# A change to a kernel

A Trainium2 kernel in raw Bass. Each change is traced through the code before it is run; then its result is given, and at the end why.

## The inputs

From the reference program:

~~~python
kernel_name = 'mk_decoder_postln_d1_seqx_r4_2d93b8'
~~~

The reference program's inputs, by name, type and shape:

~~~text
x: float32 [4, 1024, 256]
ctx_1024: float32 [4, 64, 256]
mask_1x1xSxS2_bk1: bool [1, 1, 1024, 64]
L0_attn_Wq: float32 [256, 256]
L0_attn_bq: float32 [256]
L0_attn_Wk: float32 [256, 256]
L0_attn_bk: float32 [256]
L0_attn_Wv: float32 [256, 256]
L0_attn_bv: float32 [256]
L0_attn_Wo: float32 [256, 256]
L0_attn_bo: float32 [256]
L0_xattn_w_q: float32 [256, 256]
L0_xattn_w_k: float32 [256, 256]
L0_xattn_w_v: float32 [256, 256]
L0_xattn_w_o: float32 [256, 256]
L0_ffn_w_gate: float32 [1024, 256]
L0_ffn_w_up: float32 [1024, 256]
L0_ffn_w_down: float32 [256, 1024]
~~~

## The kernel

This version passes the check below. Parts that the changes do not touch are left out, as marked.

~~~python
from contextlib import ExitStack
import concourse.bass as bass
from concourse import mybir
F32 = mybir.dt.float32
BF16 = mybir.dt.bfloat16
U8 = mybir.dt.uint8
ALU = mybir.AluOpType
ACT = mybir.ActivationFunctionType
AX = mybir.AxisListType
P = 128
BANK = 512
NBANK = 8
EPS = 1e-5
QMIN = 1e-5
QMAX = 127.0
# ... lines 16 to 23 stand in the diff
PACE = {"o": 1, "v": 1, "pv2": 1, "turn2": 1, "o2": 1, "score2": 2}
PACE_AT = {("yT", (1, 0)): 3, ("yT", (1, 1)): 2, ("o", 3): 0, ("o", 4): 0, ("o", 7): 0, ("v", 0): 0,
           ("x1T", (1, 0)): 2, ("x1T", (1, 1)): 2, ("score2", (4, 1)): 0, ("score2", (7, 1)): 0,
           ("y2T", (1, 0)): 2, ("y2T", (1, 1)): 2, ("o2", 7): 0, ("xqT", (1, 1)): 1, ("down", 7): 2}
# ... lines 28 to 30 left out
PRE_AT = [16, 17, 20, 22, 23, 28, 29, 29, 34, 39, 41, 43]
# ... lines 32 to 37 stand in the diff
    def at(self, b, n):
        return n if b is None else b * self.per + (self.setup + n)
class Unit:
    def __init__(self, kind, idx, taker, nbank=1, beside=False):
        self.kind, self.idx, self.taker, self.nbank, self.beside = kind, idx, taker, nbank, beside
        self.maxima, self.bank = [], None
# ... lines 44 to 47 left out
        self.units, self.made = [u for u in units if not u.beside], 0
        self.find = {(u.kind, u.idx): u for u in units}
# ... lines 50 to 64 left out
def decoder_layer(nc, x, ctx, mask, Wq, bq, Wk, bk, Wv, bv, Wo, bo, Xq, Xk, Xv, Xo, Wgate, Wup, Wdown, out):
    NB, T, C = x.shape
    TK = ctx.shape[1]
    H = 16
    D = C // H
    F = Wgate.shape[0]
    TB, CC, FC = T // P, C // P, F // P
    HG = 4
    NG = H // HG
# ... lines 74 to 89 stand in the diff
    def ctx_units():
# ... lines 91 to 137 left out
    prologue, whole, final = Plan(prologue_units()), Plan(batch_units(True)), Plan(batch_units(False))
    pv2_order = [u.idx for u in whole.units if u.kind == "pv2"]
    steps = []
    for g in range(NG):
        for c in range(QC):
            kbs = (c + 1) * BANK // P
            for kb in range(kbs):
                off = max(0, kb * P - c * BANK)
                steps.append((g, c, kb, off, kb * P >= c * BANK, kb == 0, kb == kbs - 1))
    NS = len(steps)
    SPG = NS // NG
    ends = [n for n, s in enumerate(steps) if s[6]]
    diag_count = [sum(s[4] for s in steps[:n + 1]) for n in range(NS)]
    max_units = []
    for qb in range(TB):
        w = (qb + 1) * P
        if w <= BANK:
# ... lines 155 to 162 stand in the diff
    early = list(first_maxima)
    next_work = [[early.pop(0) for _ in range(PACE_NEXT.get(n, 0))] for n in range(NS + 3)]
    for u in whole.units:
# ... lines 166 to 174 left out
    for g, c, kb, off, diag, first, last in steps:
# ... lines 176 to 193 left out
        bank, before = {}, {}
        for n, (kind, what) in enumerate(turn):
# ... lines 196 to 199 left out
        plan.side_bank, plan.side_before = bank, before
# ... lines 201 to 203 left out
    bank_turns(whole)
# ... lines 205 to 211 stand in the diff
        wq, wk, wv, wo = (sb(f"w_{n}", [P, CC, C]) for n in "qkvo")
# ... lines 213 to 219 stand in the diff
        causal = sb("causal", [P, P], BF16)
        maskT = sb("maskT", [TK, T], BF16)
        off_id = sb("off_id", [TK, HC, TK], BF16)
        pick = sb("pick", [H, H, TK], BF16)
        headmask = sb("headmask", [P, HC])
# ... lines 225 to 229 left out
        y = sb("y", [P, TB, C])
        xT = sb("xT", [P, CC, T])
        ctx_t = sb("ctx_t", [P, C])
        ctxT = sb("ctxT", [P, CC, P])
# ... lines 234 to 246 stand in the diff
        stats, mv = sb("stats", [P, TB, 6]), sb("mv", [P, TB, 2])
        veps, rstd = sb("veps", [P, TB]), sb("rstd", [P, TB])
# ... lines 249 to 255 stand in the diff
        def view(at, n, dt=F32):
# ... lines 257 to 272 stand in the diff
        xqT = view(5 * F, CT // 2, BF16).rearrange("p (c t) -> p c t", c=CC)
        raw = [xt[:].rearrange("p t c -> p (t c)"), view(0, CT), view(4 * F, CT)]
        xraw = [view(2 * F + n * CC * C, CC * C) for n in range(4)]
        mask_h = shift2T[:, 0:TB * TK]
        mask_raw = shift2T[:, TB * TK:TB * TK * 3 // 2].bitcast(U8)
        ps = st.enter_context(nc.psum_tensor("ps", [P, NBANK, BANK], F32))
# ... lines 279 to 282 left out
        def sem(name, setup=0, per=0):
            return Signal(st.enter_context(nc.semaphore(name)), setup, per)
# ... lines 285 to 287 left out
        wo_loaded = sem("wo_loaded")
# ... lines 289 to 294 stand in the diff
        wscale_ready = sem("wscale_ready")
# ... lines 296 to 301 left out
        ctx_loaded = sem("ctx_loaded", 0, 32)
# ... lines 303 to 319 stand in the diff
        mask_begun = st.enter_context(nc.semaphore("mask_begun"))
        pv_done = sem("pv_done", 0, NS)
        o_copied = sem("o_copied", 0, NG * QC)
        o_turned = sem("o_turned", 0, NG * QC)
        rden_ready = sem("rden_ready", 0, 2 * NG * QC)
        y_ready = sem("y_ready", 0, NG * QC)
        aggregate_begun = st.enter_context(nc.semaphore("aggregate_begun"))
        stats_made = sem("stats_made", 0, 3 * QC)
        stats_ready = sem("stats_ready", 0, 3 * QC)
        veps_ready = sem("veps_ready", 0, 3 * QC)
        rstd_ready = sem("rstd_ready", 0, 3 * QC)
        normed = sem("normed", 0, 3 * TB)
        dve_small = sem("dve_small", 0, 2 * QC + 2 * TB)
        x_scaled = sem("x_scaled", 0, QC)
        x_rounded = sem("x_rounded", 0, QC)
        dq_ready = sem("dq_ready", 0, QC)
# ... lines 336 to 338 left out
        stored = sem("stored", 16, 16)
# ... lines 340 to 366 stand in the diff
            for dst, src in ((bq_c, bq), (bk_c, bk)):
                sp.dma_start(dst[:], src.rearrange("(c p) -> p c", p=P),
                             allow_slow_non_contiguous=True).then_inc(kq_loaded.sem, 16)
            sp.dma_start(wv[:], Wv.rearrange("(c p) n -> p c n", p=P)).then_inc(v_loaded.sem, 16)
            sp.dma_start(bv_b[:], bv.partition_broadcast(P)).then_inc(v_loaded.sem, 16)
            for dst, src in zip(xraw, (Xq, Xk, Xv, Xo)):
                sp.dma_start(dst.rearrange("p (c n) -> p c n", c=CC),
                             src.rearrange("(c p) n -> p c n", p=P)).then_inc(xw_loaded.sem, 16)
            for r in range(2):
                sp.dma_start(ctx_t[r * TK:(r + 1) * TK, :], ctx[0]).then_inc(ctx_loaded.sem, 16)
            sp.dma_start(mask_raw.rearrange("p (t k) -> p t k", k=TK),
                         mask[0, 0].rearrange("(t p) k -> p t k", p=P)).then_inc(xw_loaded.sem, 16)
            sp.dma_start(bo_b[:], bo.partition_broadcast(P)).then_inc(wo_loaded.sem, 16)
            sp.dma_start(wo[:], Wo.rearrange("(c p) n -> p c n", p=P)).then_inc(wo_loaded.sem, 16)
# ... lines 381 to 389 stand in the diff
            sp.sem_inc(stored.sem, stored.setup)
            def batch(b, plan, following):
                if following:
                    sp.dma_start(x_next, x_v[b + 1]).then_inc(x_loaded.sem, 16)
                sp.wait_ge(stored.sem, stored.at(b, 0))
                sp.dma_start(xt[:], x_v[b]).then_inc(res_loaded.sem, 16)
# ... lines 396 to 414 stand in the diff
        @block.gpsimd
        def _(pool):
            n_const = [0]
            def made(ins):
                n_const[0] += 1
                ins.then_inc(pool_ready.sem, 1)
                pool.wait_ge(pool_ready.sem, n_const[0])
            for t in (ident, ident_h):
# ... lines 423 to 428 stand in the diff
            made(pool.memset(causal[:], 0.0))
            made(pool.affine_select(out=causal[:], in_=causal[:], compare_op=ALU.is_ge, fill=NEG, base=0,
                                    pattern=[[-1, P]], channel_multiplier=1))
            made(pool.memset(off_id[:], 0.0))
            made(pool.affine_select(out=off_id[:], in_=off_id[:], compare_op=ALU.not_equal, fill=OFF, base=0,
                                    pattern=[[0, HC], [-1, TK]], channel_multiplier=1))
# ... lines 435 to 452 stand in the diff
                        pool.sem_inc(mask_begun)
                        blk = probs[:, n % 3, :, 0:P]
                        pool.affine_select(out=blk, in_=blk, compare_op=ALU.is_ge, fill=0.0, base=0,
                                           pattern=[[0, HG], [1, P]], channel_multiplier=-1
                                           ).then_inc(probs_masked.sem, 1)
                    if 0 <= n - BIAS_AT < TB:
                        t = n - BIAS_AT
# ... lines 460 to 473 stand in the diff
                c, h = u.idx
                for i in blocks:
                    mm = pe.transpose(ps[:, u.bank, i * P:(i + 1) * P], src[:, h * TH + i, c * P:(c + 1) * P], ident[:])
# ... lines 477 to 487 left out
            def make(b, bt, plan, u, part=None):
# ... lines 489 to 613 left out
                    pe.wait_ge(act_taken.sem, act_taken.at(b, find["xqT", (CC - 1, u.idx // TH)].taken))
# ... lines 615 to 624 left out
                elif kind == "down":
                    side_free(b, plan, u)
                    pe.wait_ge(act_taken.sem, act_taken.at(b, find["hT", u.idx].taken))
# ... lines 628 to 630 left out
                if part != 0:
                    mm.then_inc(unit_ready.sem, 1)
            def side_free(b, plan, what):
                kind, before = plan.side_before[what] or (None, None)
                if kind in ("max", "early"):
                    g, i = before
                    bm = b + 1 if kind == "early" else b
                    pe.wait_ge(max_taken.sem, max_taken.at(bm, g * NM + i + 1))
                if kind in ("pre", "down"):
                    pe.wait_ge(dve_taken.sem, dve_taken.at(b, before.taken))
# ... lines 641 to 649 stand in the diff
                        pe.wait_ge(max_taken.sem, max_taken.at(bt, EARLY_MAXIMA))
                    bank = plan.side_bank[g, i]
                else:
                    bank, taken = setup_bank(n)
# ... lines 654 to 662 stand in the diff
                mm.then_inc(max_scores.sem, 1)
            def scores(b, n, pair):
                g, c, kb, off, diag, first, last = steps[n]
# ... lines 666 to 675 stand in the diff
                pe.wait_ge(probs_ready.sem, probs_ready.at(b, 2 * n + 2))
                if diag:
                    pe.wait_ge(probs_masked.sem, probs_masked.at(b, diag_count[n]))
# ... lines 679 to 685 stand in the diff
                pe.wait_ge(act_taken.sem, act_taken.at(b, 0))
                pe.wait_ge(dve_taken.sem, dve_taken.at(b, 0))
                for n in range(NS + 3):
# ... lines 689 to 692 left out
                        del work[:count]
# ... lines 694 to 700 stand in the diff
                        for u in pre_work[n] if halved else []:
# ... lines 702 to 727 left out
            for u in prologue.units:
                if u.kind == "xwT" and u.idx == 0:
                    pe.wait_ge(consts_ready.sem, 1)
# ... lines 731 to 733 left out
            pe.wait_ge(act_taken.sem, prologue.count["act"])
            pe.wait_ge(dve_taken.sem, prologue.count["dve"])
            for g, i in setup_rest:
# ... lines 737 to 743 stand in the diff
                    for g, i in u.maxima:
                        max_unit(b, b + 1, whole, g, i)
            attention(NB - 1, final)
# ... lines 747 to 749 left out
        def _(act):
            def take(b, bt, plan, u):
                act.wait_ge(unit_ready.sem, unit_ready.at(b, u.ready))
# ... lines 753 to 761 left out
                elif kind == "xwT":
                    ins = act.activation(xw[u.idx][:].rearrange("p d e -> p (d e)"), ps[:, k, :], ACT.Copy)
                elif kind == "maskT":
                    ins = act.activation(maskT[:], bank_h(k)[0:TK, :], ACT.Copy)
                elif kind == "wT":
                    n, d = u.idx
                    ins = act.activation((gateT, upT)[n][:, d, :], two_banks(k), ACT.Identity, bias=unround_c[:, 0:1])
                elif kind == "wdT":
                    ins = act.activation(downT[:, :, u.idx * P:(u.idx + 1) * P],
                                         two_banks(k).rearrange("p (f o) -> p f o", f=FC), ACT.Identity,
# ... lines 772 to 780 stand in the diff
                    p, h = u.idx
                    if h > 0:
                        act.wait_ge(unit_ready.sem, unit_ready.at(b, find["pv2", (p // 2, h - 1)].ready))
                    ins = act.activation(p2[:, p, :], ps[:, k, :], ACT.Exp)
                elif kind == "pv2":
                    n = pv2_order.index(u.idx)
                    if n >= 2:
                        act.wait_ge(unit_ready.sem, unit_ready.at(b, find["turn2", pv2_order[n - 2]].ready))
                    ins = act.activation(o_sb[:, n % 2, :], ps[:, k, :], ACT.Copy)
# ... lines 790 to 799 left out
                elif kind == "hT":
                    if u.idx >= 2:
                        act.wait_ge(unit_ready.sem, unit_ready.at(b, find["down", u.idx - 2].ready))
                    ins = act.activation(hT[:, u.idx % 2, :, :].rearrange("p f t -> p (f t)"),
                                         two_banks(k), ACT.Identity, bias=unround_c[:, 0:1])
                ins.then_inc(act_taken.sem, 1)
            def round_hidden(b, t):
                act.wait_ge(hid_scaled.sem, hid_scaled.at(b, t + 1))
                act.activation(hid[t % len(hid)], hid[t % len(hid)], ACT.Identity, bias=round_c[:, 0:1],
                               scale=qs2[:, t:t + 1]).then_inc(hid_rounded.sem, 1)
            def round_tokens(b, h):
                act.wait_ge(x_scaled.sem, x_scaled.at(b, h + 1))
                for t in range(h * TH, (h + 1) * TH):
                    ins = act.activation(xqr[:, t, :], xt[:, t, :], ACT.Identity, bias=round_c[:, 0:1], scale=qs[:, t:t + 1])
# ... lines 814 to 828 stand in the diff
                            act.activation(y[:].rearrange("p t c -> p (t c)"), raw[n], ACT.Abs, accum_out=wsum[:, n:n + 1]
# ... lines 830 to 845 left out
            def attention(b):
                for n in range(NS + 2):
                    if n < NS:
                        g, c, kb, off, diag, first, last = steps[n]
                        for pair in range(2):
                            act.wait_ge(scores_ready.sem, scores_ready.at(b, 2 * n + pair + 1))
# ... lines 852 to 856 left out
                    if n - 2 in ends:
# ... lines 858 to 861 left out
# ... lines 862 to 923 stand in the diff
            def take(b, bt, plan, u):
                dve.wait_ge(unit_ready.sem, unit_ready.at(b, u.ready))
                kind, k, find = u.kind, u.bank, plan.find
                if kind == "xT":
                    c, h = u.idx
                    ins = dve.tensor_copy(xT[:, c, h * BANK:(h + 1) * BANK], ps[:, k, :])
                elif kind == "kq":
# ... lines 931 to 941 stand in the diff
                elif kind == "k2":
                    for dst in (k2h, k2):
                        ins = dve.tensor_tensor(dst[:, u.idx, :, :], ps[:, k, 0:TK].unsqueeze(1).broadcast_to([P, HC, TK]),
                                                headmask[:].unsqueeze(2).broadcast_to([P, HC, TK]), ALU.mult)
                elif kind == "v2":
                    src = ps[:, k, 0:C].rearrange("p (n i d) -> p n i d", i=2, d=D)
                    dve.tensor_copy(v2[0:TK, :, 0, 0:D], src[0:TK, :, 0, :])
                    ins = dve.tensor_copy(v2[TK:P, :, 1, 0:D], src[TK:P, :, 1, :])
                elif kind == "wsum":
                    ins = dve.tensor_scalar(wmean[:], ps[:, k, 0:3], WCOUNT, QMIN, ALU.mult, ALU.max)
                elif kind in ("o", "o2"):
                    if kind == "o" and u.idx == 0:
                        dve.wait_ge(biased.sem, biased.at(b, TB))
                    ins = dve.tensor_tensor(xt[:, u.idx, :], ps[:, k, 0:C], xt[:, u.idx, :], ALU.add)
                elif kind == "max2":
                    t, e = u.idx
                    ins = dve.tensor_reduce(shift2[:, t, e * HC:(e + 1) * HC],
                                            ps[:, k, :].rearrange("p (h k) -> p h k", k=TK), AX.X, ALU.max, negate=True)
                elif kind == "max2T":
# ... lines 961 to 967 stand in the diff
                    dve.wait_ge(act_taken.sem, act_taken.at(b, find["gate", t].taken))
                    if t >= len(hid):
                        dve.wait_ge(unit_ready.sem, unit_ready.at(b, find["hT", t - len(hid)].ready))
                    ins = dve.scalar_tensor_tensor(hid[t % len(hid)], two_banks(k),
# ... lines 972 to 977 left out
                ins.then_inc(dve_taken.sem, 1)
            def norm_stats(b, i, h, summed):
                dve.wait_ge(dve_taken.sem, dve_taken.at(b, summed.taken))
# ... lines 981 to 1019 left out
            def take_max(b, plan, g, i):
                qb, k0, w, heads, diag = max_units[i]
                n = g * NM + i
                if plan is not prologue:
                    bank = plan.side_bank[g, i]
                else:
                    bank = setup_bank(n)[0]
                dve.wait_ge(max_scores.sem, max_scores.at(b, n + 1))
                dve.tensor_reduce(shift[:, g % 2, k0 // BANK, heads[0]:heads[-1] + 1, qb],
                                  ps[:, bank, 0:len(heads) * w].rearrange("p (h w) -> p h w", w=w),
# ... lines 1030 to 1041 stand in the diff
                        take_max(b, plan, g, i)
# ... lines 1043 to 1045 left out
                    if n - 3 in ends:
# ... lines 1047 to 1056 stand in the diff
                    at = (u.kind, u.idx)
                    if u.kind == "v" and b is None and u.idx == 0:
# ... lines 1059 to 1061 left out
                        dve.tensor_copy(mask_h, mask_raw).then_inc(mask_ready.sem, 1)
# ... lines 1063 to 1071 stand in the diff
                    if at == ("o", TH - 1):
                        norm_stats(b, 0, 0, u)
                    if at == ("o", TH + 1):
# ... lines 1075 to 1099 left out
            def weight_means(u):
                dve.wait_ge(dve_taken.sem, u.taken)
                dve.tensor_scalar(wdq[:], wmean[:], 1.0 / QMAX, None, ALU.mult)
                dve.reciprocal(wscale[:], wmean[:]).then_inc(wscale_ready.sem, 1)
            def ternary(n):
                dve.wait_ge(tern_rounded.sem, n + 1)
# ... lines 1106 to 1116 stand in the diff
            attention(NB - 1, final)
            units(NB - 1, None, final)
            norm_apply(NB - 1, 2, 1)
# ... lines 1120 to 1137 left out
~~~

## The check

Each version is built for the chip and then run in the instruction-level simulator with its race detector on. The run must end, and the outputs must be finite and agree with the reference within bounds. A version can fail by a data race, a semaphore race, a deadlock, NaN or inf, wrong values, a read of memory that it has not written, or a refusal by the build. The simulator fills memory that was never written with NaN and refuses most reads of bytes that still belong to an earlier tile.

## Change 1, to the kernel above

~~~diff
--- before.py
+++ after.py
@@ -16,8 +16,6 @@
 ROUND = 1.5 * 2.0 ** 23
 NEG = -1e30
 OFF = -2.0 ** 100
-Q_PART = [0, 0, 1, 1, 0, 2]
-K_PART = [0, 1, 0, 1, 2, 0]
 MAX_BANK = 6
 EARLY_MAXIMA = 82
 PACE_NEXT = {42: 1, 44: 1, 46: 1, 47: 1, 48: 2, 49: 2, 50: 2}
@@ -32,6 +30,7 @@
 PACE_SETUP = {"maskT": 12, "wsum": 8, "wT": 2, "wdT": 2}
 SETUP_MAX_BANKS = 4
 BIAS_AT = 16
+HALVES_AT = [31, 45]
 class Signal:
     def __init__(self, sem, setup, per):
         self.sem, self.setup, self.per = sem, setup, per
@@ -74,16 +73,21 @@
     HC = P // D
     QC = T // BANK
     TH = BANK // P
-    KR = len(Q_PART) * D
-    SH = KR
+    RT = 32
+    NR = P // RT
+    QSLOTS = 3
     DV = 32
     SCALE = float(D) ** -0.5
     WCOUNT = 1.0 / (F * C)
-    SLOTS = 4
-    assert P % D == 0 and T % BANK == 0 and 2 * TK == P and SH % 32 == 0 and C == 2 * P
+    assert P % D == 0 and T % BANK == 0 and 2 * TK == P and RT == 2 * D and NR == HG and C == 2 * P
     pieces = [(t, e, h) for e in range(CC) for t in range(2) for h in range(QC)]
     NP = len(pieces)
-    assert NP == CC * SLOTS
+    PPE = NP // CC
+    def heads_of(g):
+        e, s = g // 2, g % 2
+        return [e * HC + 2 * r + s for r in range(NR)]
+    def slot(b, e):
+        return (b * CC + e) % QSLOTS
     def projected(beside):
         return ([Unit("xT", (c, h), "dve" if beside else "act", beside=beside) for h in range(QC) for c in range(CC)]
                 + [Unit("kq", n, "dve", beside=beside) for n in range(NP)])
@@ -155,8 +159,8 @@
             n = 1 if BANK // w == 3 else BANK // w
             max_units += [(qb, 0, w, list(range(h, min(h + n, HG))), True) for h in range(0, HG, n)]
         else:
-            for h in range(HG):
-                max_units += [(qb, 0, BANK, [h], False), (qb, BANK, w - BANK, [h], True)]
+            max_units += [(qb, 0, BANK, [h], False) for h in range(HG)]
+            max_units += [(qb, BANK, w - BANK, [h], True) for h in range(HG)]
     NM = len(max_units)
     stream = [(g, i) for g in range(NG) for i in range(NM)]
     first_maxima, late = stream[:EARLY_MAXIMA], stream[EARLY_MAXIMA:]
@@ -205,7 +209,6 @@
     bank_turns(final)
     x_v = x.rearrange("b (t p) c -> b p t c", p=P)
     out_v = out.rearrange("b (t p) c -> b p t c", p=P)
-    scratch = nc.dram_tensor("parts_dram", [2, 3, C, T], BF16).ap()
     with ExitStack() as st:
         def sb(name, shape, dt=F32):
             return st.enter_context(nc.sbuf_tensor(name, shape, dt))
@@ -213,7 +216,10 @@
         xw = [sb(f"xw_{n}", [P, CC, C]) for n in "qkvo"]
         gateT, upT = sb("gateT", [P, CC, F], BF16), sb("upT", [P, CC, F], BF16)
         downT = sb("downT", [P, FC, C], BF16)
-        bq_c, bk_c, bqs_c = sb("bq_c", [P, CC]), sb("bk_c", [P, CC]), sb("bqs_c", [P, CC])
+        bq_c, bk_c = sb("bq_c", [P, CC]), sb("bk_c", [P, CC])
+        side_mask, side_one = sb("side_mask", [P, 2]), sb("side_one", [P, 2])
+        q_scale = sb("q_scale", [P, 2])
+        k_bias, q_bias = sb("k_bias", [P, 2, CC]), sb("q_bias", [P, 2, CC])
         bv_b, bo_b = sb("bv_b", [P, C]), sb("bo_b", [P, C])
         ident, ident_h = sb("ident", [P, P]), sb("ident_h", [P, P], BF16)
         ones = sb("ones", [P, P])
@@ -234,13 +240,14 @@
         k2 = sb("k2", [P, CC, HC, TK])
         k2h = sb("k2h", [P, CC, HC, TK], BF16)
         v2 = sb("v2", [P, H // 2, 2, DV])
-        q_stack, k_stack = sb("q_stack", [P, H, T], BF16), sb("k_stack", [P, H, T], BF16)
+        qm, km = sb("qm", [P, QSLOTS, 2, T]), sb("km", [P, QSLOTS, 2, T])
+        qh, kh = sb("qh", [P, CC, 2, T], BF16), sb("kh", [P, CC, 2, T], BF16)
         v_aug = sb("v_aug", [P, TB, H, DV])
         probs = sb("probs", [P, 3, HG, BANK])
         o_sb = sb("o_sb", [P, 2, BANK])
         shift = sb("shift", [P, 2, 2, HG, TB])
-        shift_h = sb("shift_h", [P, HG * TB], BF16)
-        shiftT = sb("shiftT", [P, HG * TB], BF16)
+        shift_m = sb("shift_m", [P, HG * TB])
+        shiftT = sb("shiftT", [P, HG * TB])
         rden = sb("rden", [P, 2, HG * HG])
         shift2 = sb("shift2", [P, TB, H], BF16)
         shift2T = sb("shift2T", [P, T], BF16)
@@ -249,7 +256,6 @@
         amax, qs = sb("amax", [P, TB]), sb("qs", [P, TB])
         dq_g, dq_u = sb("dq_g", [P, TB]), sb("dq_u", [P, TB])
         amax2, qs2, dq_d = sb("amax2", [P, TB]), sb("qs2", [P, TB]), sb("dq_d", [P, TB])
-        some_parts = sb("some_parts", [P, 2, 3, BANK], BF16)
         region = sb("region", [P, 2 * CC * T])
         CT = CC * T
         probs_f = probs[:].rearrange("p s h q -> p (s h q)")
@@ -257,16 +263,11 @@
             v = probs_f[:, at:at + n]
             return v.bitcast(dt) if dt != F32 else v
         x_next = region[:, 0:CT].rearrange("p (t c) -> p t c", t=TB)
-        full = region[:, CT:CT + 2 * BANK].rearrange("p (n q) -> p n q", n=2)
-        rests = region[:, CT + 2 * BANK:CT + 4 * BANK].rearrange("p (n q) -> p n q", n=2)
-        part_n = 3 * BANK // 2
-        parts = [some_parts[:, n, :, :] for n in range(2)]
-        parts += [region[:, n * part_n:(n + 1) * part_n].bitcast(BF16).rearrange("p (i q) -> p i q", i=3) for n in range(2)]
         turned = region[:, CT:2 * CT].rearrange("p (c t) -> p c t", c=CC)
         q2T = region[:, 0:CT].rearrange("p (c t) -> p c t", c=CC)
         q2h = view(4 * F, CT // 2, BF16).rearrange("p (c t) -> p c t", c=CC)
         p2 = probs[:, 0:2, :, :].rearrange("p s h q -> p (s h) q")
-        xqr = q_stack[:, H // 2:H, :].rearrange("p h t -> p (h t)")[:, 0:2 * CT].bitcast(F32).rearrange("p (t c) -> p t c", t=TB)
+        xqr = y
         gated = region[:, 0:2 * F].rearrange("p (n f) -> p n f", n=2)
         hid = [region[:, CT + n * F:CT + (n + 1) * F] for n in range(2)] + [view(2 * F, F)]
         hT = view(3 * F, F, BF16).rearrange("p (n f t) -> p n f t", n=2, f=FC)
@@ -289,6 +290,7 @@
         ffn_loaded = sem("ffn_loaded")
         pool_ready = sem("pool_ready")
         consts_ready = sem("consts_ready")
+        mask_made = sem("mask_made")
         bias_scaled = sem("bias_scaled")
         mask_ready = sem("mask_ready")
         wsum_ready = sem("wsum_ready")
@@ -303,17 +305,12 @@
         unit_ready = sem("unit_ready", prologue.made, whole.made)
         act_taken = sem("act_taken", prologue.count["act"], whole.count["act"])
         dve_taken = sem("dve_taken", prologue.count["dve"], whole.count["dve"])
-        high_ready = sem("high_ready", 0, NP)
-        rest_ready = sem("rest_ready", 0, NP)
-        mid_ready = sem("mid_ready", 0, NP)
-        low_ready = sem("low_ready", 0, NP)
-        part_stored = [sem(f"part_stored{n}", 0, 16 * NP // SLOTS) for n in range(SLOTS)]
-        stack_loaded = [sem(f"stack_loaded{e}", 0, 16 * 2 * len(Q_PART)) for e in range(CC)]
+        halves_ready = sem("halves_ready", 0, 4 * CC)
         max_scores = sem("max_scores", 0, NM * NG)
         max_taken = sem("max_taken", 0, NM * NG)
         shift_ready = sem("shift_ready", 0, NG)
         shift_turned = sem("shift_turned", 0, NG)
-        shift_loaded = sem("shift_loaded", 0, 16 * HG * NG)
+        shift_loaded = sem("shift_loaded", 0, 16 * HG * HG * NG)
         scores_ready = sem("scores_ready", 0, 2 * NS)
         probs_ready = sem("probs_ready", 0, 2 * NS)
         probs_masked = sem("probs_masked", 0, diag_count[-1])
@@ -340,27 +337,15 @@
         block = st.enter_context(nc.Block())
         @block.sync
         def _(sp):
-            def store_parts(bt, e):
-                for n, (t, e_n, h) in enumerate(pieces):
-                    if e_n == e:
-                        sp.wait_ge(low_ready.sem, low_ready.at(bt, n + 1))
-                        sp.dma_start(scratch[t, :, e * P:(e + 1) * P, h * BANK:(h + 1) * BANK].rearrange("i p q -> p i q"),
-                                     parts[n % SLOTS]).then_inc(part_stored[n % SLOTS].sem, 16)
-            def load_stacks(b, bt, e):
-                for m in range(SLOTS):
-                    sp.wait_ge(part_stored[m].sem, part_stored[m].at(bt, 16 * (e + 1)))
-                for t, (stack, order) in enumerate(((k_stack, K_PART), (q_stack, Q_PART))):
-                    if b is not None and t == 1 and e == CC - 1:
-                        sp.wait_ge(unit_ready.sem, unit_ready.at(b, whole.find["xqT", (CC - 1, QC - 1)].ready))
-                    for j, i in enumerate(order):
-                        sp.dma_start(stack[j * D:(j + 1) * D, e * HC:(e + 1) * HC, :],
-                                     scratch[t, i, e * P:(e + 1) * P, :].rearrange("(h d) n -> d h n", d=D)
-                                     ).then_inc(stack_loaded[e].sem, 16)
             def load_shift(bt, g):
                 sp.wait_ge(shift_turned.sem, shift_turned.at(bt, g + 1))
-                row = q_stack[SH:SH + 1, g * HG:(g + 1) * HG, :].rearrange("o h (t i q) -> o i (h t) q", i=HG, q=P // HG)
-                for i in range(HG):
-                    sp.dma_start(row[:, i], shiftT[i * 32:(i + 1) * 32, :]).then_inc(shift_loaded.sem, 16)
+                e, s = g // 2, g % 2
+                rows = qm[:, slot(bt, e), s, :].rearrange("p (t i q) -> p i t q", i=HG, q=P // HG)
+                for r in range(NR):
+                    at = RT * r + D * (1 - s)
+                    for i in range(HG):
+                        sp.dma_start(rows[at:at + 1, i], shiftT[i * 32 + r * TB:i * 32 + (r + 1) * TB, :]
+                                     ).then_inc(shift_loaded.sem, 16)
             sp.dma_start(y[:], x_v[0]).then_inc(first_loaded.sem, 16)
             for dst, src in ((wk, Wk), (wq, Wq)):
                 sp.dma_start(dst[:], src.rearrange("(c p) n -> p c n", p=P)).then_inc(kq_loaded.sem, 16)
@@ -381,9 +366,6 @@
             for dst, src in zip(raw, (Wgate, Wup, Wdown)):
                 sp.dma_start(dst.rearrange("p (c n) -> p c n", n=src.shape[1]),
                              src.rearrange("(c p) n -> p c n", p=P)).then_inc(ffn_loaded.sem, 16)
-            for e in range(CC):
-                store_parts(0, e)
-                load_stacks(None, 0, e)
             for g in range(EARLY):
                 load_shift(0, g)
             sp.wait_ge(unit_ready.sem, prologue.find["wT", (0, CC - 1)].ready)
@@ -396,19 +378,14 @@
                 for g in range(EARLY, NG):
                     load_shift(b, g)
                 if following:
-                    for e in range(CC):
-                        store_parts(b + 1, e)
-                        if e == 0:
-                            load_stacks(b, b + 1, e)
                     sp.wait_ge(unit_ready.sem, unit_ready.at(b, plan.find["yT", (0, 0)].ready))
                     for r in range(2):
                         sp.dma_start(ctx_t[r * TK:(r + 1) * TK, :], ctx[b + 1]).then_inc(ctx_loaded.sem, 16)
-                    load_stacks(b, b + 1, CC - 1)
                     for g in range(EARLY):
                         load_shift(b + 1, g)
                 sp.wait_ge(normed.sem, normed.at(b, 3 * TB))
                 sp.dma_start(out_v[b], xt[:]).then_inc(stored.sem, 16)
-            with sp.Fori(0, NB - 1) as b:
+            for b in range(NB - 1):
                 batch(b, whole, True)
             batch(NB - 1, final, False)
             sp.wait_ge(stored.sem, (NB + 1) * stored.per)
@@ -423,6 +400,12 @@
                 made(pool.memset(t[:], 0.0))
                 made(pool.affine_select(out=t[:], in_=t[:], compare_op=ALU.not_equal, fill=1.0, base=0,
                                         pattern=[[-1, P]], channel_multiplier=1))
+            made(pool.memset(headmask[:], 1.0))
+            made(pool.affine_select(out=headmask[:], in_=headmask[:], compare_op=ALU.is_ge, fill=0.0, base=0,
+                                    pattern=[[-D, HC]], channel_multiplier=1))
+            made(pool.affine_select(out=headmask[:], in_=headmask[:], compare_op=ALU.is_ge, fill=0.0, base=D - 1,
+                                    pattern=[[D, HC]], channel_multiplier=-1))
+            pool.sem_inc(mask_made.sem, 1)
             made(pool.memset(round_c[:], ROUND))
             made(pool.memset(unround_c[:], -ROUND))
             made(pool.memset(ones[:], 1.0))
@@ -435,18 +418,19 @@
             made(pool.memset(pick[:], 0.0))
             made(pool.affine_select(out=pick[:], in_=pick[:], compare_op=ALU.not_equal, fill=1.0, base=0,
                                     pattern=[[-1, H], [0, TK]], channel_multiplier=1))
-            made(pool.memset(headmask[:], 1.0))
-            made(pool.affine_select(out=headmask[:], in_=headmask[:], compare_op=ALU.is_ge, fill=0.0, base=0,
-                                    pattern=[[-D, HC]], channel_multiplier=1))
-            made(pool.affine_select(out=headmask[:], in_=headmask[:], compare_op=ALU.is_ge, fill=0.0, base=D - 1,
-                                    pattern=[[D, HC]], channel_multiplier=-1))
             made(pool.memset(half[:], -0.5))
-            made(pool.memset(k_stack[SH:SH + 1, :, :], 1.0))
             made(pool.memset(shift[:], -NEG))
             made(pool.memset(v2[:], 0.0))
             made(pool.memset(v2[0:TK, :, 0, D:DV], 1.0))
             pool.memset(v2[TK:P, :, 1, D:DV], 1.0).then_inc(consts_ready.sem, 1)
-            def batch(b):
+            def halves(b, bt, plan, e):
+                pool.wait_ge(dve_taken.sem, dve_taken.at(b, plan.find["kq", PPE * (e + 1) - 1].taken))
+                if bt > 0:
+                    pool.wait_ge(max_scores.sem, max_scores.at(bt - 1, NM * 2 * (e + 1)))
+                for s in range(2):
+                    for dst, src in ((kh, km), (qh, qm)):
+                        pool.tensor_copy(dst[:, e, s, :], src[:, slot(bt, e), s, :]).then_inc(halves_ready.sem, 1)
+            def batch(b, following):
                 for n, (g, c, kb, off, diag, first, last) in enumerate(steps):
                     if diag:
                         pool.wait_ge(probs_ready.sem, probs_ready.at(b, 2 * n + 2))
@@ -460,14 +444,19 @@
                         if t == 0:
                             pool.wait_ge(res_loaded.sem, res_loaded.at(b, 16))
                         pool.tensor_tensor(xt[:, t, :], xt[:, t, :], bo_b[:], ALU.add).then_inc(biased.sem, 1)
+                    if following and n in HALVES_AT:
+                        halves(b, b + 1, whole, HALVES_AT.index(n))
                 for i in range(3 * QC):
                     half_t = slice((i % QC) * TH, (i % QC + 1) * TH)
                     pool.wait_ge(veps_ready.sem, veps_ready.at(b, i + 1))
                     pool.tensor_tensor(rstd[:, half_t], veps[:, half_t], half[:], ALU.pow).then_inc(rstd_ready.sem, 1)
+            pool.wait_ge(consts_ready.sem, 1)
+            for e in range(CC):
+                halves(None, 0, prologue, e)
             pool.wait_ge(wo_loaded.sem, 32)
-            with pool.Fori(0, NB - 1) as b:
-                batch(b)
-            batch(NB - 1)
+            for b in range(NB - 1):
+                batch(b, True)
+            batch(NB - 1, False)
         @block.tensor
         def _(pe):
             def turn(u, src, blocks=range(TH)):
@@ -641,9 +630,9 @@
             def max_unit(b, bt, plan, g, i):
                 qb, k0, w, heads, diag = max_units[i]
                 n = g * NM + i
-                if i == 0 and g % (NG // CC) == 0:
-                    e = g * CC // NG
-                    pe.wait_ge(stack_loaded[e].sem, stack_loaded[e].at(bt, stack_loaded[e].per))
+                e, s = g // 2, g % 2
+                if i == 0 and s == 0:
+                    pe.wait_ge(halves_ready.sem, halves_ready.at(bt, 4 * (e + 1)))
                 if plan is not prologue:
                     side_free(b, plan, (g, i))
                     if (g, i) == stream[EARLY_MAXIMA]:
@@ -654,9 +643,9 @@
                     if taken:
                         pe.wait_ge(max_taken.sem, taken)
                 for j, hl in enumerate(heads):
-                    h = g * HG + hl
-                    mm = pe.matmul(ps[:, bank, j * w:(j + 1) * w], q_stack[0:KR, h, qb * P:(qb + 1) * P],
-                                   k_stack[0:KR, h, k0:k0 + w], start=True, stop=not diag)
+                    rows = slice(RT * hl, RT * (hl + 1))
+                    mm = pe.matmul(ps[:, bank, j * w:(j + 1) * w], qh[rows, e, s, qb * P:(qb + 1) * P],
+                                   kh[rows, e, s, k0:k0 + w], start=True, stop=not diag)
                     if diag:
                         mm = pe.matmul(ps[:, bank, (j + 1) * w - P:(j + 1) * w], ident_h[:], causal[:],
                                        start=False, stop=True)
@@ -666,10 +655,11 @@
                 m = 2 * n + pair
                 if m >= 2:
                     pe.wait_ge(probs_ready.sem, probs_ready.at(b, m - 1))
-                for i in range(2):
-                    h = g * HG + 2 * pair + i
-                    mm = pe.matmul(ps[:, 2 * pair + i, 0:BANK - off], k_stack[0:SH + 1, h, kb * P:(kb + 1) * P],
-                                   q_stack[0:SH + 1, h, c * BANK + off:(c + 1) * BANK], start=True, stop=True)
+                at = slot(b, g // 2)
+                for i in range(2 * pair, 2 * pair + 2):
+                    rows = slice(RT * i, RT * (i + 1))
+                    mm = pe.matmul(ps[:, i, 0:BANK - off], km[rows, at, g % 2, kb * P:(kb + 1) * P],
+                                   qm[rows, at, g % 2, c * BANK + off:(c + 1) * BANK], start=True, stop=True)
                 mm.then_inc(scores_ready.sem, 1)
             def outputs(b, n):
                 g, c, kb, off, diag, first, last = steps[n]
@@ -679,7 +669,7 @@
                 if first and g > 0:
                     pe.wait_ge(y_ready.sem, y_ready.at(b, (g - 1) * QC + c + 1))
                 for i in range(HG):
-                    mm = pe.matmul(ps[DV * i:DV * (i + 1), 4 + c, off:BANK], v_aug[:, kb, g * HG + i, :],
+                    mm = pe.matmul(ps[DV * i:DV * (i + 1), 4 + c, off:BANK], v_aug[:, kb, heads_of(g)[i], :],
                                    probs[:, n % 3, i, 0:BANK - off], start=first, stop=last)
                 mm.then_inc(pv_done.sem, 1)
             def attention(b, plan):
@@ -694,7 +684,7 @@
                     if n < NS:
                         if n % SPG == 0:
                             g = n // SPG
-                            pe.wait_ge(shift_loaded.sem, shift_loaded.at(b, 16 * HG * (g + 1)))
+                            pe.wait_ge(shift_loaded.sem, shift_loaded.at(b, 16 * HG * HG * (g + 1)))
                         some(1)
                         scores(b, n, 0)
                         halved = plan.beside and not max_work[n] and not next_work[n]
@@ -737,7 +727,7 @@
                 max_unit(None, 0, prologue, g, i)
             pe.wait_ge(max_taken.sem, EARLY_MAXIMA)
             pe.wait_ge(wo_loaded.sem, 32)
-            with pe.Fori(0, NB - 1) as b:
+            for b in range(NB - 1):
                 attention(b, whole)
                 for u in whole.units:
                     make(b, b + 1, whole, u)
@@ -772,9 +762,6 @@
                                          bias=unround_c[:, 0:1])
                 elif kind == "q2":
                     e, h = u.idx
-                    if bt is not None and u.idx == (0, 0):
-                        for sig in part_stored:
-                            act.wait_ge(sig.sem, sig.at(bt, sig.per))
                     for dst in (q2h, q2T):
                         ins = act.activation(dst[:, e, h * BANK:(h + 1) * BANK], ps[:, k, :], ACT.Copy, scale=SCALE)
                 elif kind == "score2":
@@ -814,15 +801,6 @@
                 ins.then_inc(x_rounded.sem, 1)
             def units(b, bt, plan):
                 for u in plan.units:
-                    if u.kind == "kq":
-                        n = u.idx
-                        if n >= SLOTS:
-                            act.wait_ge(part_stored[n % SLOTS].sem, 16 * (n // SLOTS))
-                        act.wait_ge(dve_taken.sem, u.taken)
-                        act.activation(parts[n % SLOTS][:, 0, :], full[:, n % 2, :], ACT.Copy).then_inc(high_ready.sem, 1)
-                        for m in range(max(0, n - 1), n if n < NP - 1 else NP):
-                            act.wait_ge(rest_ready.sem, m + 1)
-                            act.activation(parts[m % SLOTS][:, 1, :], rests[:, m % 2, :], ACT.Copy).then_inc(mid_ready.sem, 1)
                     if u.kind == "wsum":
                         act.wait_ge(ffn_loaded.sem, 48)
                         for n in range(3):
@@ -862,62 +840,21 @@
                         act.activation(o_sb[:, m % 2, :], ps[:, 4 + steps[n - 2][1], :], ACT.Copy
                                        ).then_inc(o_copied.sem, 1)
             units(None, 0, prologue)
-            with act.Fori(0, NB - 1) as b:
+            for b in range(NB - 1):
                 attention(b)
                 units(b, b + 1, whole)
             attention(NB - 1)
             units(NB - 1, None, final)
         @block.vector
         def _(dve):
-            def high(b, bt, plan, n):
-                if n >= SLOTS:
-                    dve.wait_ge(part_stored[n % SLOTS].sem, part_stored[n % SLOTS].at(bt, 16 * (n // SLOTS)))
-                dve.wait_ge(dve_taken.sem, dve_taken.at(b, plan.find["kq", n].taken))
-                dve.tensor_copy(parts[n % SLOTS][:, 0, :], full[:, n % 2, :]).then_inc(high_ready.sem, 1)
-            def rest(bt, n):
-                if n >= 2:
-                    dve.wait_ge(low_ready.sem, low_ready.at(bt, n - 1))
-                dve.wait_ge(high_ready.sem, high_ready.at(bt, n + 1))
-                dve.tensor_tensor(rests[:, n % 2, :], full[:, n % 2, :], parts[n % SLOTS][:, 0, :], ALU.subtract
-                                  ).then_inc(rest_ready.sem, 1)
-            def middle(bt, n):
-                dve.wait_ge(rest_ready.sem, rest_ready.at(bt, n + 1))
-                dve.tensor_copy(parts[n % SLOTS][:, 1, :], rests[:, n % 2, :]).then_inc(mid_ready.sem, 1)
-            def low(bt, n):
-                dve.wait_ge(mid_ready.sem, mid_ready.at(bt, n + 1))
-                dve.tensor_tensor(parts[n % SLOTS][:, 2, :], rests[:, n % 2, :], parts[n % SLOTS][:, 1, :], ALU.subtract
-                                  ).then_inc(low_ready.sem, 1)
-            def prepare(b, bt, plan, u):
-                take(b, bt, plan, u)
-                if u.kind == "kq":
-                    n = u.idx
-                    if n >= 1:
-                        rest(bt, n - 1)
-                    high(b, bt, plan, n)
-                    if n >= 1:
-                        middle(bt, n - 1)
-                        low(bt, n - 1)
-                    if n == NP - 1:
-                        rest(bt, n)
-                        middle(bt, n)
-                        low(bt, n)
-            def prepare_first(u):
-                take(None, 0, prologue, u)
-                n = u.idx
-                if n >= 2:
-                    low(0, n - 2)
-                if n >= 1:
-                    rest(0, n - 1)
-                if n == NP - 1:
-                    low(0, n - 1)
-                    rest(0, n)
-                    low(0, n)
-            def normalise(b, m, src, g, c, ready):
+            y_self = y[:].rearrange("p t (e r s d) -> p t e r s d", e=CC, s=2, d=D)
+            y_cross = y[:].rearrange("p t (g h d) -> p t g h d", g=NG, d=D)
+            def normalise(b, m, src, dst, ready):
                 o = src.rearrange("p (n d) -> p n d", d=DV)
                 dve.reciprocal(rden[:, m % 2, :], o[:, :, D]).then_inc(rden_ready.sem, 1)
                 dve.wait_ge(rden_ready.sem, rden_ready.at(b, m + 1))
                 dve.tensor_tensor(
-                    y[:, c * TH:(c + 1) * TH, g * HG * D:(g + 1) * HG * D].rearrange("p i (h d) -> p i h d", d=D),
+                    dst,
                     o[:, :, 0:D].rearrange("p (i h) d -> p i h d", h=HG),
                     rden[:, m % 2, :].rearrange("p (i h) -> p i h", h=HG).unsqueeze(3).broadcast_to([P, TH, HG, D]),
                     ALU.mult).then_inc(ready.sem, 1)
@@ -931,11 +868,13 @@
                     n = u.idx
                     t, e, h = pieces[n]
                     if b is None and n == 0:
-                        dve.wait_ge(bias_scaled.sem, 1)
-                    if n >= 2:
-                        dve.wait_ge(rest_ready.sem, rest_ready.at(bt, n - 1))
-                    bias, scale = ((bk_c, 1.0), (bqs_c, SCALE))[t]
-                    ins = dve.tensor_scalar(full[:, n % 2, :], ps[:, k, :], scale, bias[:, e:e + 1], ALU.mult, ALU.add)
+                        dve.wait_ge(bias_scaled.sem, 3)
+                    if e > 0 and bt > 0:
+                        dve.wait_ge(scores_ready.sem, scores_ready.at(bt - 1, SPG * NG))
+                    dst, bias, scale = ((km, k_bias, side_mask), (qm, q_bias, q_scale))[t]
+                    for s in range(2):
+                        ins = dve.tensor_scalar(dst[:, slot(bt, e), s, h * BANK:(h + 1) * BANK], ps[:, k, :],
+                                                scale[:, s:s + 1], bias[:, s, e:e + 1], ALU.mult, ALU.add)
                 elif kind == "v":
                     ins = dve.tensor_tensor(v_aug[:, u.idx, :, 0:D], ps[:, k, 0:C].rearrange("p (h d) -> p h d", d=D),
                                             bv_b[:].rearrange("p (h d) -> p h d", d=D), ALU.add)
@@ -961,7 +900,8 @@
                     ins = dve.tensor_copy(shift2T[0:H, u.idx * BANK:(u.idx + 1) * BANK], bank_h(k)[0:H, 0:BANK])
                 elif kind == "turn2":
                     g, h = u.idx
-                    normalise(b, NG * QC + pv2_order.index(u.idx), ps[:, k, :], g, h, dve_taken)
+                    normalise(b, NG * QC + pv2_order.index(u.idx), ps[:, k, :],
+                              y_cross[:, h * TH:(h + 1) * TH, g, :, :], dve_taken)
                     return
                 elif kind == "up":
                     t = u.idx
@@ -1030,12 +970,12 @@
                                   AX.X, ALU.max, negate=True).then_inc(max_taken.sem, 1)
                 if i == NM - 1:
                     dve.wait_ge(max_taken.sem, max_taken.at(b, n + 1))
-                    dve.tensor_tensor(shift_h[:].rearrange("p (h t) -> p h t", t=TB), shift[:, g % 2, 0, :, :],
+                    dve.tensor_tensor(shift_m[:].rearrange("p (h t) -> p h t", t=TB), shift[:, g % 2, 0, :, :],
                                       shift[:, g % 2, 1, :, :], ALU.min).then_inc(shift_ready.sem, 1)
                     dve.wait_ge(shift_ready.sem, shift_ready.at(b, g + 1))
                     if g > 0:
-                        dve.wait_ge(shift_loaded.sem, shift_loaded.at(b, 16 * HG * g))
-                    dve.transpose(shiftT[:], shift_h[:]).then_inc(shift_turned.sem, 1)
+                        dve.wait_ge(shift_loaded.sem, shift_loaded.at(b, 16 * HG * HG * g))
+                    dve.transpose(shiftT[:], shift_m[:]).then_inc(shift_turned.sem, 1)
             def attention(b, plan):
                 for n in range(NS + 3):
                     for g, i in max_work[n] if n < NS else []:
@@ -1047,10 +987,10 @@
                         m = ends.index(n - 3)
                         g, c = steps[n - 3][0:2]
                         dve.wait_ge(o_turned.sem, o_turned.at(b, m + 1))
-                        normalise(b, m, ps[:, 4 + c, :], g, c, y_ready)
+                        normalise(b, m, ps[:, 4 + c, :], y_self[:, c * TH:(c + 1) * TH, g // 2, :, g % 2, :], y_ready)
                     if plan.beside and n < NS:
                         for u in pre_work[n]:
-                            prepare(b, b + 1, plan, u)
+                            take(b, b + 1, plan, u)
             def units(b, bt, plan):
                 small[0] = 0
                 for u in plan.units:
@@ -1063,9 +1003,7 @@
                     if at == ("wT", (0, 0)):
                         for n in range(3):
                             ternary(n)
-                    if u.kind == "kq":
-                        prepare_first(u)
-                    elif u.taker == "dve":
+                    if u.taker == "dve":
                         take(b, bt, plan, u)
                     if u.kind == "wsum":
                         weight_means(u)
@@ -1106,11 +1044,25 @@
                 dve.tensor_scalar(raw[n], raw[n], ROUND - 1.0, ROUND + 1.0, ALU.max, ALU.min).then_inc(tern_ready.sem, 1)
             dve.memset(v_aug[:, :, :, D:DV], 1.0)
             dve.wait_ge(kq_loaded.sem, 64)
-            dve.tensor_scalar(bqs_c[:], bq_c[:], SCALE, None, ALU.mult).then_inc(bias_scaled.sem, 1)
+            dve.wait_ge(mask_made.sem, 1)
+            dve.tensor_reduce(side_mask[:], headmask[:].rearrange("p (r s) -> p s r", s=2), AX.X, ALU.add)
+            lone = ident[:].rearrange("p (r j) -> p j r", j=RT)
+            dve.tensor_reduce(side_one[:, 0:1], lone[:, D, :], AX.X, ALU.add)
+            dve.tensor_reduce(side_one[:, 1:2], lone[:, 0, :], AX.X, ALU.add).then_inc(bias_scaled.sem, 1)
+            dve.wait_ge(bias_scaled.sem, 1)
+            dve.tensor_scalar(q_scale[:], side_mask[:], SCALE, None, ALU.mult)
+            for s in range(2):
+                ins = dve.tensor_scalar(k_bias[:, s, :], bk_c[:], side_mask[:, s:s + 1], side_one[:, s:s + 1],
+                                        ALU.mult, ALU.add)
+            ins.then_inc(bias_scaled.sem, 1)
+            dve.wait_ge(bias_scaled.sem, 2)
+            for s in range(2):
+                ins = dve.tensor_scalar(q_bias[:, s, :], bq_c[:], q_scale[:, s:s + 1], None, ALU.mult)
+            ins.then_inc(bias_scaled.sem, 1)
             units(None, 0, prologue)
             for g, i in setup_rest:
                 take_max(0, prologue, g, i)
-            with dve.Fori(0, NB - 1) as b:
+            for b in range(NB - 1):
                 attention(b, whole)
                 units(b, b + 1, whole)
                 norm_apply(b, 2, 1)
~~~

### Trace

1. Diff inventory.
- Constants: Q_PART and K_PART go, HALVES_AT = [31, 45] arrives. RT, NR, QSLOTS, PPE, heads_of and slot are new.
- max_units lists the undiagonal units of qb ≥ 4 before the diagonal ones.
- The DRAM scratch, q_stack, k_stack, some_parts, full, rests and parts go. qm, km (fp32, three slots) and qh, kh (bf16) arrive. shift_m and shiftT become fp32. xqr becomes y.
- Semaphores: mask_made and halves_ready are new, five part/stack families go, shift_loaded per batch is 16·4·4·4 = 1024.
- SP: part stores and stack loads go, load_shift writes qm rows.
- Pool: headmask moves up, halves() is added. PE: 32-row matmuls. Act: the parts work and the q2 wait go. DVE: kq writes masked copies, new y views and bias setup.
- Four engine Fori loops and SP's become Python loops.

2. Sizes. D=16, HC=8, CC=2, TH=4. The raw weight views and `assert C == 2 * P` give C=256, with QC=2, TB=8, T=1024. Removed: stacks 64 KiB, some_parts 6 KiB. Added: qm+km 2·3·2·1024·4 = 48 KiB, qh+kh 16 KiB. Space shrinks by nearly 6 KiB.

3. Is the head layout right? Head e*8+2r+s sits at rows 16(2r+s) = 32r+16s. side_mask sums headmask over r, so it marks side s. `lone[:, D, :]` picks ident columns 32r+16, so side_one[:,0] is 1 there, and column 1 is 1 at 32r. km gets ps·mask + (bk·mask + one): head rows, one row of 1, zeros. qm gets zero in that row until `at = RT * r + D * (1 - s)` is overwritten: row 16 for s=0, row 0 for s=1. Both agree with side_one. In qh the row is 0, so the maxima are unshifted.

4. Shift DMA. The 32×32 transpose puts shift_m[32i+q, 8r+t] at shiftT[32i+8r+t, q]. The source slice is 8×32, the destination [1, 8, 32] lands on token 128t+32i+q. That is right. There are 16 DMAs per group, and 16·16 = 256 matches `16 * HG * HG * (g + 1)`. shiftT is rewritten only after `16 * HG * HG * g`; for g=0 the previous batch's loads were awaited by PE at step 36, whose scores lead to DVE's o_turned waits.

5. Setup on DVE. Does DVE read headmask or ident too soon? `made` waits for each Pool instruction, and `pool.sem_inc(mask_made.sem, 1)` follows ident and headmask. DVE waits for it. side_mask and side_one are read after bias_scaled 1, q_scale after 2, and kq after `wait_ge(bias_scaled.sem, 3)`. The increments are on the last instruction of each batch on a strict FIFO engine. `kq_loaded` 64 covers bk_c and bq_c. Moving headmask changes pool_ready counts for later constants only; any numeric wait on them is in left-out lines.

6. Slots. slot(bt,e) = (2bt+e)%3. Batch 0 uses 0,1; batch 1 uses 2,0; batch 2 uses 1,2. Batch 1's e=1 overwrites slot 0 of batch 0, e=0. The guard is `scores_ready.at(bt - 1, SPG * NG)` = 48. SPG=12, two increments per step, so 48 means 24 steps, exactly groups 0 and 1. Batch 2's e=0 overwrites slot 1 of batch 0, e=1; DVE passed batch 0's last o_turned, which follows all its scores. Shift DMAs into the old slot were awaited by PE before those scores, and the halves copies by the maxima.

7. halves order. The kq pieces run e outermost, so kq 3 and kq 7 end each e, matching `PPE * (e + 1) - 1`. The copy waits for that dve_taken. Overwriting qh/kh[e] waits for max_scores at NM·2(e+1): NM = 1+2+4+4+32 = 43, so 86 and 172. The maxima wait for `4 * (e + 1)` at s==0, which covers both sides. load_shift follows shift_turned, hence max_scores, hence the copies, so the copy never sees shift values.

8. Does Pool block a cycle? PRE_AT places 4 xT at 16..22, then kq at 23, 28, 29, 29, 34, 39, 41, 43. Pool stops at 31 for kq 3 (step 29) and at 45 for kq 7 (step 43). PE and DVE at steps 29 and 43 need masks only of diagonal steps up to 27 and 39, which Pool has made. Groups 0–1 maxima are needed before step 12 and all maxima before 36. Next-batch maxima start at 42 and need only e=0, because 82 < 86. In the prologue Pool needs only DVE's kq units, which precede the maxima. No cycle appears.

9. Row tiles. Scores put four heads in four banks: `ps[:, i, ...]`. Could packed max units put two row tiles into one bank at once, which the Trainium skill's PSUM page calls a collision? qb 0 places heads 0..3 in one bank, but every unit with more than one head is diagonal, so a 128-row ident_h matmul stands between each pair. The undiagonal units hold one head each, with a bank per unit. start=True for head j+1 clears only bits, and head j is already finished. Starts 0/32/64/96 are legal row tiles.

10. xqr = y. Round writes tokens of half h after x_scaled(h+1), which follows o2 of that half, which contracts y2T over both c. Other-half tokens are untouched. The next batch writes y after o_turned, behind the xqT transposes on PE. Prologue Abs scratch into y now relies on act having taken the xT units itself; they are act-taken when not beside, though the exact unit order is in left-out lines. Use of y by the left-out norm code cannot be checked.

11. Removed q2 wait. It guarded parts living in region 0:CT. The parts are gone; x_next still lies there, and q2 on act waits for unit_ready, after the xT transposes on PE. The next x_next load follows SP's `normed` wait, so FFN users of region are done.

12. Outputs. v_aug uses heads_of(g)[i]; y_self [.., g//2, :, g%2, :] is [P, 4, 4, 16] at head e*8+2r+s. y_cross keeps the old columns. Pool's fp32→bf16 copy is SBUF only. Python loops give integer b, which `bt > 0` needs, and no kq falls in the final plan's prework.

13. Weighing. The riskiest new access is DVE's kq write into the slot shared with the previous batch; `scores_ready.at(bt - 1, SPG * NG)` closes it. The residue is left-out norm code touching y, and the fp32 transpose. A pass is the forecast.

Verdict before the run: it passes the check (chance of passing: 83 in 100).

### Result

The version failed with a data race.

~~~text
PsumBankConflict: PSUM bank conflict (core 0): PE WRITE(ps) and the earlier PE WRITE(ps) both use PSUM bank 6, partitions 0-31, and nothing orders them: the earlier instruction is PE instruction #81 and engine PE is only synchronized with PE instructions through #66. PSUM collision: two Tensor Engine matmuls from different row tiles (stationary operands at SBUF partitions 0 and 32, tiling mode 32x128) write the same PSUM bank quadrant (partitions 0-127 and 0-127) without ordering. The PE array runs different row tiles of one tiling mode concurrently; on trn2 this is NRT error 1004 (PSUM_COLLISION) at 4 or more fp32 columns per matmul and silently wrong sums at 1-2 columns.
Prior Instruction I-1074 :  PE Matmult wait:S[halves_ready]>=4 out=[dt.float32@ps_set+3072:[[4096, 128], [1, 128]]] in=[dt.bfloat16@kh_set:[[4096, 32], [1, 128]], dt.bfloat16@qh_set:[[4096, 32], [1, 128]]] start_tensor_calc=True stop_tensor_calc=False tile_size=(32, 128) tile_position=(0, 0) 
Current Instruction I-1076 :  PE Matmult out=[dt.float32@ps_set+3200:[[4096, 128], [1, 128]]] in=[dt.bfloat16@kh_set+131072:[[4096, 32], [1, 128]], dt.bfloat16@qh_set+131072:[[4096, 32], [1, 128]]] start_tensor_calc=True stop_tensor_calc=False tile_size=(32, 128) tile_position=(32, 0) 
~~~

## Trying a fix

Instructions I-1074 and I-1076 both write bank 6, at `ps_set+3072` and `+3200`: columns 0-127 and 128-255. That is the qb 0 unit of `max_units`, where w = 128 packs four heads; qb 1 packs two. The change's `rows = slice(RT * hl, RT * (hl + 1))` puts head 0 in row tile (0, 0) and head 1 in (32, 0). Step 9 raised this, but took the `ident_h` matmul between them for an order. To the detector it supplies none: PE is synchronized only through #66, and #81 is later. A repair must make PE wait for each head's last matmul before the next head writes that bank. A semaphore in `max_unit` covers both packed widths and leaves NM, the banks and `EARLY_MAXIMA` alone; splitting units would shift all of them. `scores` keeps one row tile per bank.

~~~diff
--- before.py
+++ after.py
@@ -316,4 +316,5 @@
         probs_masked = sem("probs_masked", 0, diag_count[-1])
         mask_begun = st.enter_context(nc.semaphore("mask_begun"))
+        head_done = st.enter_context(nc.semaphore("head_done"))
         pv_done = sem("pv_done", 0, NS)
         o_copied = sem("o_copied", 0, NG * QC)
@@ -628,4 +629,5 @@
                 if kind in ("pre", "down"):
                     pe.wait_ge(dve_taken.sem, dve_taken.at(b, before.taken))
+            n_heads = [0]
             def max_unit(b, bt, plan, g, i):
                 qb, k0, w, heads, diag = max_units[i]
@@ -644,4 +646,8 @@
                         pe.wait_ge(max_taken.sem, taken)
                 for j, hl in enumerate(heads):
+                    if j > 0:
+                        n_heads[0] += 1
+                        mm.then_inc(head_done, 1)
+                        pe.wait_ge(head_done, n_heads[0])
                     rows = slice(RT * hl, RT * (hl + 1))
                     mm = pe.matmul(ps[:, bank, j * w:(j + 1) * w], qh[rows, e, s, qb * P:(qb + 1) * P],
~~~

Each packed head now starts after the previous head's `ident_h` matmul has completed, and PE completes matmuls in order, so the pair is ordered. The count rises by 3 + 1 + 1 = 5 per group, 20 per batch, and PE's loop is a Python loop, so the absolute count holds. PE waits only on its own earlier work, so no cycle arises. `max_scores` keeps one increment per unit. The remaining risk is a later fault, such as left-out code using `y` or the fp32 transpose. Chance of passing: 68 in 100.

The patched version passed the check.

The run confirms that waits between the heads of a packed unit cure the fault; the patched version was not run on a chip. The change's layout stays. "A repair must make PE wait" is too strong: `max_units` could give each head its own unit. That would "shift all of them" wrongly includes `EARLY_MAXIMA = 82`, a constant; NM would become 48.

## Why change 1 failed

The rule stands in the message and on the Trainium skill's PSUM page: different row tiles may not write one bank at the same time, and software must order them. Before the change the operands were `q_stack[0:KR, ...]`, KR = 96, all starting at partition 0, which protected the same packing.

Whether a chip would be harmed is unclear. That page gives measured collisions between row tiles of one tiling mode, but no run here puts a pair with the full-height `ident_h` matmul between them on a chip.

The trace in hindsight. Step 9 found the right place and closed it wrongly. It said "a 128-row ident_h matmul stands between each pair" and assumed that this instruction orders the two row tiles. The message counts synchronisation alone.

The loop shows the danger before any run: `ps[:, bank, j * w:(j + 1) * w]` keeps one bank while `rows` moves from partition 0 to 32, 64 and 96, and in the failing version no `wait_ge` stands inside the loop. The patched version puts one there. The remark that `start=True` clears only bits concerns accumulation, not simultaneous writes.

Step 1 is one short where it says that five part/stack families of semaphores go. Six go: `high_ready`, `rest_ready`, `mid_ready`, `low_ready`, `part_stored` and `stack_loaded`. Step 13 named the `kq` write as the riskiest access and so passed over the packed units.

These counts hold: NM = 1+2+4+4+32 = 43, 256 shift increments per group, 48 score increments for the 24 steps of groups 0 and 1 (96 per batch), and 70 KiB removed against 64 KiB added. Step 9's observation that undiagonal units hold one head each is also right.

To carry over. When a change moves matmul operands from one start partition to several 32-row tiles, list every PSUM bank and quadrant that two of those tiles write in one tiling mode and require a synchronising wait, direct or through another engine, or an explicit drain between the writes. The check does not accept a full-height matmul in between as that order.
